# A change to a kernel

A Trainium2 kernel in raw Bass. Each change is traced through the code before it is run; then its result is given, and at the end why.

## The inputs

The reference program's inputs, by name, type and shape:

~~~text
L0_attn_x: float32 [1, 1024, 256]
L0_attn_Wq: float32 [256, 256]
L0_attn_bq: float32 [256]
L0_attn_Wk: float32 [256, 256]
L0_attn_bk: float32 [256]
L0_attn_Wv: float32 [256, 256]
L0_attn_bv: float32 [256]
L0_attn_Wo: float32 [256, 256]
L0_attn_bo: float32 [256]
L0_ffn_gate_w: float32 [16, 256]
L0_ffn_gate_b: float32 [16]
L0_ffn_w1: float32 [16, 176, 256]
L0_ffn_b1: float32 [16, 176]
L0_ffn_w2: float32 [16, 256, 176]
L0_ffn_b2: float32 [16, 256]
L0_ffn_w3: float32 [16, 176, 256]
L0_ffn_b3: float32 [16, 176]
L0_ffn_ws1: float32 [352, 256]
L0_ffn_bs1: float32 [352]
L0_ffn_ws2: float32 [256, 352]
L0_ffn_bs2: float32 [256]
L0_ffn_ws3: float32 [352, 256]
L0_ffn_bs3: float32 [352]
L1_attn_W_qkv: float32 [256, 3072]
L1_attn_W_out: float32 [2048, 256]
L1_attn_s: float32 [1, 8, 4]
L1_ffn_ln1_w: float32 [256]
L1_ffn_ln2_w: float32 [256]
L1_ffn_Wq: float32 [256, 256]
L1_ffn_Wk: float32 [256, 256]
L1_ffn_Wv: float32 [256, 256]
L1_ffn_Wo: float32 [256, 256]
L1_ffn_A: float32 [256, 16]
L1_ffn_B: float32 [16, 1024]
L1_ffn_W_in_base: float32 [1024, 256]
L1_ffn_W_up_base: float32 [1024, 256]
L1_ffn_W_down: float32 [256, 1024]
L2_attn_Wq: float32 [2048, 256]
L2_attn_Wk: float32 [2048, 256]
L2_attn_Wv: float32 [2048, 256]
L2_attn_Wg: float32 [2048, 256]
L2_attn_Wo: float32 [256, 2048]
L2_attn_Ws1: float32 [16, 256]
L2_attn_Ws2: float32 [1024, 16]
L2_attn_bs2: float32 [1024]
L2_attn_g_norm_weight: float32 [128]
L2_ffn_gate: float32 [256, 32]
L2_ffn_gate_up_proj: float32 [32, 256, 192]
L2_ffn_down_proj: float32 [32, 96, 256]
L3_attn_Wq: float32 [256, 256]
L3_attn_Wv: float32 [256, 256]
L3_attn_Wg: float32 [256, 256]
L3_attn_Wo: float32 [256, 256]
L3_attn_beta: float32 [16]
L3_attn_ln_g: float32 [256]
L3_attn_ln_b: float32 [256]
L3_ffn_gate_weight: float32 [16, 256]
L3_ffn_expert_bias: float32 [16]
L3_ffn_gate_proj: float32 [16, 128, 256]
L3_ffn_up_proj: float32 [16, 128, 256]
L3_ffn_down_proj: float32 [16, 256, 128]
L3_ffn_shared_gate: float32 [128, 256]
L3_ffn_shared_up: float32 [128, 256]
L3_ffn_shared_down: float32 [256, 128]
~~~

## The kernel

This version passes the check below. Parts that the changes do not touch are left out, as marked.

~~~python
import numpy as np
import concourse.bass as bass
from concourse import mybir
from contextlib import ExitStack
F32 = mybir.dt.float32
F32R = mybir.dt.float32r
BF16 = mybir.dt.bfloat16
ALU = mybir.AluOpType
ACT = mybir.ActivationFunctionType
AX = mybir.AxisListType
P = 128
T = 1024
# ... lines 13 to 15 left out
NH = T // HALF
TB = T // P
# ... lines 18 to 228 left out
def moe(nc, core, name, w_dram, n_chunks, n_ahead, kind=None, E=16, top_k=0, gate_w=None, bias_row=None, sel_w=None,
# ... lines 230 to 233 left out
    first = shared if routed else n_chunks
    with ExitStack() as ctx:
# ... lines 236 to 333 left out
        def plain(c):
            return not routed or (isinstance(c, int) and c < first)
# ... lines 336 to 361 left out
        def _(pe):
# ... lines 363 to 372 left out
            def down(k, slot, h):
                pe.wait_ge(hl_ready, k + 1)
                begin = isinstance(k, int) and k < 2
                for m in range(DC):
                    c0 = DN + m * P
                    for n, (w, x) in enumerate(((wh, hh), (wl, hh), (wh, hl))):
                        mm = pe.matmul(acc[m][h][:, :], w[:, slot, c0:c0 + P], x[:, h, :], start=begin and n == 0,
                                       stop=False, skip_group_check=True)
                mm.then_inc(y_done, 1)
            def gate_up(c, slot, h):
# ... lines 383 to 385 left out
                if routed and isinstance(c, int) and c == first + 1:
# ... lines 387 to 391 left out
            def spread_weights(c):
# ... lines 393 to 404 left out
                if b2_dram is not None:
                    pe.wait_ge(b2_split, 2)
                    for m in range(DC):
                        for h in range(NH):
                            for w in (b2h, b2l):
                                pe.matmul(acc[m][h][:, :], w[:, m * P:(m + 1) * P], cwr[:, half(h)], start=False,
                                          stop=False, skip_group_check=True)
            def products(c, i, slot):
                pe.wait_ge(w_split, c * 3 + 3)
                at_weights = routed and isinstance(c, int) and c == first
                after_weights = routed and isinstance(c, int) and c == first + 1
# ... lines 416 to 428 left out
        def _(act):
# ... lines 430 to 442 left out
            def high(c, h):
# ... lines 444 to 446 left out
                else:
                    act.wait_ge(h_ready, k - 2 * first + 1)
# ... lines 449 to 460 left out
            def rows(c, i, slot):
                act.wait_ge(w_split, c * 3 + 3)
                if routed and isinstance(c, int) and c == first:
# ... lines 464 to 474 left out
        def _(dve):
# ... lines 476 to 550 left out
            def times_weight(c, h):
                k = c * 2 + h
                dve.wait_ge(t_ready, k + 1)
                if isinstance(c, int) and c == first:
# ... lines 555 to 562 left out
            def rows(c, i, slot):
                if routed and isinstance(c, int) and c == first:
# ... lines 565 to 574 left out
                for h in range(NH):
# ... lines 576 to 580 left out
                    if routed and isinstance(c, int) and c == 0 and h == 1 and first > 1:
                        weigh()
                    low(c, h)
                if routed and isinstance(c, int) and c == 0 and first == 1:
                    weigh()
            if routed:
                scores()
                if not first:
# ... lines 589 to 597 left out
def gemm3(pe, out, wh, wl, xh, xl, first=True, last=True):
    n, total = 0, 3 * len(wh)
    for k in range(len(wh)):
        for w, x in ((wh[k], xh[k]), (wl[k], xh[k]), (wh[k], xl[k])):
            mm = pe.matmul(out, w, x, start=first and n == 0, stop=last and n == total - 1)
            n += 1
    return mm
def decay_attention(nc, core, w_dram, cols_dram, before):
    with ExitStack() as outer:
# ... lines 607 to 614 left out
        with ExitStack() as ctx:
# ... lines 616 to 624 left out
            def first_loads(sp):
                for j, (part, dram) in enumerate(srcs):
# ... lines 627 to 782 left out
        before(sync=first_loads, gpsimd=first_splits)
# ... lines 784 to 941 left out
def attend_causal(nc, core, name, qk, v, scale, masks_dram, before, sync, gpsimd):
# ... lines 943 to 946 left out
    NP = 12
    SLOTS = 3
    PLACES = ((0, 2), (1,), (0, 1), (2,))
    steps = [(w, kb) for w, (Q, h) in enumerate(UNITS) for kb in range(KEYS_OF[h])]
    visits = [(w, qb, s) for w, (Q, h) in enumerate(UNITS) for qb in range(4 * h, 4 * h + 4) for s in range(h + 1)]
    LAST_VISIT = [max(x for x, vi in enumerate(visits) if vi[0] == w) for w in range(len(UNITS))]
    LAST_STEP = [max(x for x, st in enumerate(steps) if st[0] == w) for w in range(len(UNITS))]
    def visits_by(g):
        return min(len(visits), (6, 7, 8, 10, 12, 14, 16)[g] if g < 7 else g + 10)
    after = [[] for _ in range(len(steps) + 6)]
# ... lines 957 to 970 left out
    for Q in range(2, QUADS):
        x = min(x for x, vi in enumerate(visits) if UNITS[vi[0]][0] == Q)
        first = min(g for g in range(len(steps)) if ("A", x) in after[g])
        for i in range(4):
            after[first - 3 + min(i, 2)].append(("P", 2 * Q + i // 2, i % 2))
    placed = [e for e in head if e[0] == "P"] + [e for es in after for e in es if e[0] == "P"]
    after = [[e for k in ("A", "MP", "DR") for e in es if e[0] in k] for es in after]
# ... lines 978 to 982 left out
    use = {e: u for u, e in enumerate(uses)}
    def width(g):
        w, kb = steps[g]
        h = UNITS[w][1]
        c0 = max(0, (kb - 4 * h) * P)
        return c0, HALF - c0, kb >= 4 * h
    with ExitStack() as ctx:
# ... lines 990 to 1021 left out
        def constants(pool):
# ... lines 1023 to 1025 left out
            for kind, places in enumerate(PLACES):
# ... lines 1027 to 1037 left out
        before(constants, sync=masks_in, gpsimd=masks, scalar=first_high, vector=first_low)
# ... lines 1039 to 1041 left out
        prob = sb("prob", [P, NP, HALF])
# ... lines 1043 to 1083 left out
        def _(pe):
# ... lines 1085 to 1126 left out
            def max_rows(w):
                wait_spare(pe, ("M", w))
                pe.wait_ge(m_steps, w + 1)
                ps = spare(("M", w))
                for i in range(8):
                    mm = pe.matmul(ps[:, i // 4, (i % 4) * P:(i % 4 + 1) * P], mpos[:, w % 2, i, :], nident[:, :],
                                   start=True, stop=True)
                mm.then_inc(a_ready, 1)
            def scores(g, p):
                w, kb = steps[g]
                Q, h = UNITS[w]
                c0, n, diag = width(g)
                if kb == 0 and p == 0:
# ... lines 1140 to 1143 left out
                for u in range(2):
                    t = 4 * g + 2 * p + u
                    rows = slice(64 * u, 64 * u + K)
                    mm = pe.matmul(core.bank[2 + t % 3][:, 0:n], kt[rows, 2 * (Q % SLOTS) + p, kb * P:(kb + 1) * P],
# ... lines 1148 to 1158 left out
            def values(g):
                w, kb = steps[g]
                Q, h = UNITS[w]
                c0, n, diag = width(g)
                if kb == 0 and w:
                    pe.wait_ge(ou_done, w)
                pe.wait_ge(p_ready, 4 * g + 4)
                for b in range(4):
                    mm = pe.matmul(core.bank[5][32 * b:32 * b + 32, c0:HALF], v[:, kb, 4 * Q + b, :],
                                   prob[:, (4 * g + b) % NP, 0:n], start=kb == 0, stop=kb == KEYS_OF[h] - 1,
                                   skip_group_check=True, tile_position=(0, 32 * b))
# ... lines 1170 to 1185 left out
            def others(events):
                for kind, x, *c in events:
                    if kind == "A":
                        maxima(x)
                    elif kind == "M":
                        max_rows(x)
# ... lines 1192 to 1210 left out
        def _(act):
# ... lines 1212 to 1228 left out
            for g in range(len(steps) + 6):
                if g < len(steps):
                    c0, n, diag = width(g)
                    for b in range(4):
                        t = 4 * g + b
                        if t >= NP:
                            act.wait_ge(av_done, (t - NP) // 4 + 1)
                        act.wait_ge(s_ready, t + 1)
                        act.activation(prob[:, t % NP, 0:n], core.bank[2 + t % 3][:, 0:n], ACT.Exp,
                                       scale=scale).then_inc(p_ready, 1)
                if 8 <= g < 10:
                    high(act, g - 6)
                for e in after[g]:
                    if e[0] == "P":
                        rounding(e[1], e[2])
                for w in range(len(UNITS)):
                    if LAST_STEP[w] + 1 == g:
                        act.wait_ge(av_done, g)
                        if w >= 2:
                            act.wait_ge(on_done, w - 1)
                        act.activation(ou[:, w % 2, :], core.bank[5][:, :], ACT.Copy).then_inc(ou_done, 1)
                    if LAST_STEP[w] + 4 == g:
                        act.wait_ge(r_steps, 2 * w + 2)
                        act.activation(rx[:, :, :, :], den[:, :, :].unsqueeze(3).to_broadcast([P, 4, 4, 32]),
                                       ACT.Copy).then_inc(rx_done, 1)
        @block.vector
        def _(dve):
            def maxima(x):
                w = visits[x][0]
                h = UNITS[w][1]
                qb, s, n, diag = seg(x)
                for p in range(2):
                    dve.wait_ge(a_ready, use["A", x, p] + 1)
                    dve.tensor_reduce(mseg[:, w % 2, 2 * p:2 * p + 2, qb % 4, s], spare(("A", x, p))[:, :, 0:n], AX.X,
                                      ALU.max).then_inc(a_read, 1)
                if LAST_VISIT[w] == x:
                    dve.wait_ge(a_read, 2 * x + 2)
                    if w >= 2:
                        dve.wait_ge(m_added, w - 1)
                    out = mpos[:, w % 2, :, 48:P:64].rearrange("p (a b) u -> p a u b", a=2)
                    got = mseg[:, w % 2, :, :, :].rearrange("p (a u) b s -> p a u b s", a=2)
                    for p in range(2):
                        step = dve.tensor_tensor(out[:, p], got[:, p, :, :, 0], got[:, p, :, :, h], ALU.max)
                    step.then_inc(m_steps, 1)
            def add_maxima(w):
                Q, h = UNITS[w]
                dve.wait_ge(a_ready, use["M", w] + 1)
                rows = qt[:, 2 * (Q % SLOTS):2 * (Q % SLOTS) + 2, half(h)]
                dve.tensor_tensor(rows, rows.bitcast(F32), spare(("M", w))[:, :, :], ALU.add).then_inc(m_added, 1)
            def invert(w):
                dve.wait_ge(a_ready, use["D", w] + 1)
                if w:
                    dve.wait_ge(rx_done, w)
                got = spare(("D", w))[:, 0, 16:HALF:32].rearrange("p (b a) -> p b a", b=4)
                dve.tensor_copy(den[:, :, :], got).then_inc(r_steps, 1)
                dve.wait_ge(r_steps, 2 * w + 1)
                dve.reciprocal(den[:, :, :], den[:, :, :]).then_inc(r_steps, 1)
            def scale_products(w):
                Q, h = UNITS[w]
                dve.wait_ge(a_ready, use["R", w] + 1)
                dve.wait_ge(ou_done, w + 1)
                dve.tensor_tensor(qk[:, Q, half(h)], ou[:, w % 2, :], spare(("R", w))[:, 0, :],
                                  ALU.mult).then_inc(on_done, 1)
            for kind, x, *_ in head:
                if kind == "A":
                    maxima(x)
                elif kind == "M":
                    add_maxima(x)
            for g in range(len(steps) + 6):
                for kind, x in [e for e in after[g] if e[0] in "AM"] + [e for e in after[g] if e[0] in "DR"]:
                    if kind == "A":
                        maxima(x)
                    elif kind == "M":
                        add_maxima(x)
                    elif kind == "D":
                        invert(x)
                    elif kind == "R":
                        scale_products(x)
            dve.wait_ge(on_done, len(UNITS))
def attend_window(nc, core, name, qk, k_dram, v, scale, groups, spread_dram, masks_dram, sink, before, sync, gpsimd):
# ... lines 1309 to 1315 stand in the diff
    BANDED = [(0, 0), (1, 0), (2, 0), (3, 0), (5, 1), (6, 1), (7, 1), (4, 0), (4, 1)]
    SEGS = [(OPEN[0], BANDED[0]), (BANDED[7],), (OPEN[1], BANDED[1]), (BANDED[8],)]
    SEGS += [(OPEN[x], BANDED[x]) for x in range(2, 7)]
    SEGS = [y for x in SEGS for y in x]
    GROUPS = [(0, 1), (2,), (3, 4), (5,), (6, 7), (8, 9), (10, 11), (12, 13), (14, 15)]
    HEAD = ((0, 1), (3, 4), (6, 7), (8, 9))
    LATE = (((2,), (5,), (10, 11)), ((12, 13), (14, 15)))
    FIRST = [k for g in HEAD for k in g] + [k for gs in LATE for g in gs for k in g]
    MW = 2 * P
    BAND = P + 64
# ... lines 1326 to 1332 stand in the diff
        return max(kb * P, h * HALF), min(kb * P + BAND, (h + 1) * HALF)
    def closed(i):
        lo, hi = band(*TILES[i])
        return lo < hi
    CLOSED = [i for i in range(len(TILES)) if closed(i)]
    order = [("A", 0, k) for g in HEAD for k in g] + [("M", 0)]
    for n in range(BATCHES + 1):
        for j in range(len(TILES) // 2):
            if n == 0 and j < 2:
                order += [("A", 0, k) for g in LATE[j] for k in g]
            if n == 0 and j == 2:
                order.append(("N", 0))
            if n + 1 < BATCHES:
                if j == 7:
                    order.append(("M", n + 1))
                order += [("A", n + 1, k) for g in groups_at(n, j) for k in g]
            if 0 < n and j in (1, 2, 4):
                order.append(({1: "D", 2: "T", 4: "R"}[j], n - 1))
    use = {key: u for u, key in enumerate(order)}
    def tile(n, i, a):
        return n * ROWS + i * PER + a
# ... lines 1354 to 1363 stand in the diff
        c_in, kn_in, prep, keys_out = sem("c_in"), sem("kn_in"), sem("prep"), sem("keys_out")
        band_closed = sem("band_closed")
        k0_in, k1_ones = (sem("k0_in0"), sem("k0_in1")), sem("k1_ones")
        q_in = [sem("q_in0"), sem("q_in1")]
        q_hi, q_lo, kn_steps, k1_act, k1_dve = sem("q_hi"), sem("q_lo"), sem("kn_steps"), sem("k1_act"), sem("k1_dve")
        a_ready, a_read, m_steps, m_rows, sinks = sem("a_ready"), sem("a_read"), sem("m_steps"), sem("m_rows"), sem("sinks")
        s_ready, p_ready, av_done, sum_done = sem("s_ready"), sem("p_ready"), sem("av_done"), sem("sum_done")
        ou_done, on_done, den_copied, r_steps, rx_done = sem("ou"), sem("on"), sem("den_copied"), sem("r_steps"), sem("rx")
        spread = sb("spread", [P, TB])
        open_ = sb("open", [P, BAND])
        mk_rows = sb("mk_rows", [P, 3 * P + 64], BF16)
        nident = sb("nident", [P, P])
        mpos = sb("mpos", [P, PER, 64], F32R)
        sk = sb("sk", [P, BATCHES * PER])
        sk8 = sb("sk8", [P, BATCHES * PER])
        st_q = sb("st_q", [P, PER, T])
        kn = sb("kn", [P, 2, PER, T], F32R)
        stage = sb("stage", [P, 2, HALF])
        mk_raw = stage[:, 0, 0:2 * MW].rearrange("p (u m) -> p u m", u=2)
        mk_rows_raw = stage[:, 1, 0:3 * P + 64]
        def load_queries(sp, n, a):
            for r in range(4):
                r0 = 64 * (r % 2) + 32 * a
                sp.dma_start(st_q[32 * r:32 * r + 32, a, :], qk[r0:r0 + 32, n, :]).then_inc(q_in[a], 16)
        def first_in(sp, written):
            sp.dma_start(mk_raw[:, :, :], masks_dram[:, 0:2 * MW].rearrange("p (u m) -> p u m", u=2)).then_inc(c_in, 16)
            sp.dma_start(mk_rows_raw, masks_dram[:, 2 * MW:2 * MW + 3 * P + 64]).then_inc(c_in, 16)
            sp.dma_start(spread[:, :], spread_dram).then_inc(c_in, 16)
            sp.dma_start(sk[:, :], sink.partition_broadcast(P)).then_inc(c_in, 16)
            written(sp, 0)
            for a in range(PER):
                load_queries(sp, 0, a)
            written(sp, NQ)
            for a in range(PER):
                for r in range(4):
                    r0 = 64 * (r % 2) + 32 * a
                    sp.dma_start(core.xn[32 * r:32 * r + 32, a, :], qk[r0:r0 + 32, NQ, :]).then_inc(k0_in[a], 16)
            for G in range(1, groups):
                written(sp, NQ + G)
                sp.dma_start(k_dram[G], qk[:, NQ + G, :]).then_inc(keys_out, 16)
        def constants(pool, written):
            pool.wait_ge(c_in, 64)
            pool.tensor_scalar(open_[:, :], mk_raw[:, 0, 0:BAND], 1e30, None, ALU.add).then_inc(prep, 1)
            pool.tensor_scalar(mk_rows[:, :], mk_rows_raw, 1.0, None, ALU.mult).then_inc(prep, 1)
            pool.memset(mpos[:, :, :].bitcast(F32), 0.0).then_inc(prep, 1)
            pool.tensor_scalar(sk8[:, :], sk[:, :], 1.0 / scale, None, ALU.mult).then_inc(prep, 1)
            pool.tensor_scalar(nident[:, :], core.ident[:, :], -1.0, None, ALU.mult).then_inc(prep, 1)
        def first_keys(dve, written):
            for a in range(PER):
                dve.wait_ge(k0_in[a], 64)
                dst, st = kn[:, 0, a, :], core.xn[:, a, :]
                dve.tensor_copy(dst, st).then_inc(kn_steps, 1)
                dve.wait_ge(kn_steps, 2 * a + 1)
                dve.tensor_tensor(dst[MR[a]], st[MR[a]], dst[MR[a]].bitcast(F32), ALU.subtract).then_inc(kn_steps, 1)
        before(sync=first_in, gpsimd=constants, vector=first_keys)
        mseg = sb("mseg", [P, PER, TB, NH])
        mrow = sb("mrow", [P, PER, TB])
        esink = sb("esink", [P, 2, PER, TB])
        den = sb("den", [P, TB, PER])
        dsum = sb("dsum", [P, HALF])
        prob = sb("prob", [P, 10, HALF])
        ql = sb("ql", [P, 2, PER, T], F32R)
        k1 = sb("k1", [P, PER, T], F32R)
        QA = (core.xh, core.xl)
        st_k = qk[:, NQ + 3, :]
        slot_of = [stage[:, x, :] for x in range(2)] + [prob[:, x, :] for x in range(10)] + [qk[:, NQ + 2, half(x)] for x in range(2)]
        sum_of = [qk[:, NQ, :], qk[:, NQ + 1, :], core.xn[:, 0, :]]
        sum_of = [m.rearrange("p (a q) -> p a q", a=PER) for m in sum_of]
        rx = core.xn[:, 1, :].rearrange("p (t a d) -> p t a d", t=TB, a=PER)
        ones = core.ones_r[:, 0:32].bitcast(F32)
        ring = (core.pair[0], core.pair[3])
        block = ctx.enter_context(nc.Block())
        def spare(key):
            return ring[use[key] % 2]
        def reads(n, k):
            return n * len(SEGS) + (k if n else FIRST.index(k)) + 1
        def rows_of(n, kind="M"):
            return PER * (n + (n > 0 or kind == "N"))
        def steps_of(n, kind="M"):
            return 2 * (n + (n > 0 or kind == "N"))
        def wait_spare(pe, key):
            u = use[key] - 2
            if u < 0:
                return
            kind, n = order[u][0], order[u][1]
            if kind == "A":
                pe.wait_ge(a_read, reads(n, order[u][2]))
            elif kind in "MN":
                pe.wait_ge(m_rows, rows_of(n, kind) + PER)
            elif kind == "D":
                pe.wait_ge(den_copied, n + 1)
            elif kind == "T":
                pe.wait_ge(r_steps, 2 * n + 1)
            else:
                pe.wait_ge(on_done, n + 1)
        def wait_weights(eng, n, i, a):
            eng.wait_ge(p_ready, tile(n, i, a) + 1)
            if closed(i):
                eng.wait_ge(band_closed, (n * len(CLOSED) + CLOSED.index(i)) * PER + a + 1)
        def queries_low(eng, n, a):
            eng.wait_ge(q_hi, PER * (n + 1) + a + 1 if n else PER * NH)
            eng.tensor_tensor(ql[HI[a], n % 2, a, :], st_q[HI[a], a, :], QA[n % 2][HI[a], a, :].bitcast(F32),
                              ALU.subtract).then_inc(q_lo, 1)
        @block.sync
        def _(sp):
            def keys(G, a):
                sp.wait_ge(kn_steps, G * 4 + 2 * a)
                if G == 1 and not a:
                    sp.wait_ge(keys_out, 16 * (groups - 1))
                for r in range(4):
                    r0 = 64 * (r % 2) + 32 * a
                    sp.dma_start(st_k[32 * r:32 * r + 32], k_dram[G, r0:r0 + 32, :]).then_inc(kn_in, 16)
            def queries(n):
                for a in range(PER):
                    sp.wait_ge(q_lo, (n - 1) * PER + a + 1)
                    load_queries(sp, n, a)
            queries(1)
            for n in range(BATCHES):
                G = n // 4 + 1
                if n % 4 in (1, 2) and G < groups:
                    keys(G, n % 4 - 1)
                if n + 2 < BATCHES:
                    queries(n + 2)
            sp.wait_ge(kn_steps, 4 * groups)
            sync(sp)
        @block.gpsimd
        def _(pool):
            for a in range(PER):
                one = core.ones_r[MR[a], 0:1].bitcast(F32).to_broadcast([64, T])
                pool.tensor_tensor(k1[MR[a], a, :], one, one, ALU.mult).then_inc(k1_ones, 1)
# ... lines 1494 to 1512 stand in the diff
            pool.wait_ge(s_ready, ROWS * (BATCHES - 1))
            gpsimd(pool)
        @block.tensor
        def _(pe):
            def maxima(n, k):
                qb, s = SEGS[k]
                G = n // 4
                if n == 0:
                    pe.wait_ge(q_hi, PER * (1 + qb // 4))
                elif k == 0:
                    pe.wait_ge(q_hi, PER * (n + 2))
                    if n % 4 == 0:
                        pe.wait_ge(kn_steps, G * 4 + 4)
                wait_spare(pe, ("A", n, k))
                ps = spare(("A", n, k))
                lo, hi = masked(k)
                for a in range(PER):
                    mm = pe.matmul(ps[:, a, :], QA[n % 2][HI[a], a, qb * P:(qb + 1) * P],
                                   kn[HI[a], G % 2, a, half(s)], start=True, stop=lo >= hi, tile_position=(64 * a, 0))
                if lo >= hi:
                    mm.then_inc(a_ready, 1)
            def masked(k):
                qb, s = SEGS[k]
                return max((qb + 1) * P - BAND, s * HALF), min((qb + 1) * P, (s + 1) * HALF)
            def mask_maxima(n, k):
                qb, s = SEGS[k]
                lo, hi = masked(k)
                if lo >= hi:
                    return
                ps = spare(("A", n, k))
                for c in range((lo - (qb + 1) * P + BAND) // 64, 3):
                    c0 = (qb + 1) * P - BAND + 64 * c
                    if c0 >= hi:
                        continue
                    for a in range(PER):
                        mm = pe.matmul(ps[:, a, c0 - s * HALF:c0 - s * HALF + 64], mk_rows[HI[a], c * P:(c + 1) * P],
                                       mk_rows[HI[a], 3 * P:3 * P + 64], start=False, stop=c0 + 64 == hi,
                                       tile_position=(64 * a, 0))
                mm.then_inc(a_ready, 1)
            def max_rows(n, kind="M"):
                wait_spare(pe, (kind, n))
                pe.wait_ge(m_steps, steps_of(n, kind) + 2)
                ps = spare((kind, n))
                for a in range(PER):
                    mm = pe.matmul(ps[MR[a], 0, 0:P], mpos[:, a, :].bitcast(F32), nident[:, :], start=True, stop=True,
                                   tile_position=(0, 64 - 64 * a))
                mm.then_inc(a_ready, 1)
            def scores(n, i, a):
                h, kb = TILES[i]
                G = n // 4
                t = tile(n, i, a)
                bank = core.bank[2 + t % 3]
                if i == 0:
                    pe.wait_ge(m_rows, rows_of(n) + a + 1)
                    pe.wait_ge(q_lo, PER * n + a + 1)
                if n == 0 and i == TB:
                    pe.wait_ge(m_rows, rows_of(n, "N") + a + 1)
                if i == 0 and a == 0:
                    if n == 0:
                        pe.wait_ge(k1_ones, PER)
                    if n % 4 == 0:
                        pe.wait_ge(k1_act, G + 1)
                        pe.wait_ge(k1_dve, G + 1)
                if t >= 3:
                    pe.wait_ge(p_ready, t - 2)
                keys = slice(kb * P, (kb + 1) * P)
                pe.matmul(bank[:, :], kn[:, G % 2, a, keys], QA[n % 2][:, a, half(h)], start=True, stop=False)
                pe.matmul(bank[:, :], k1[:, a, keys], ql[:, n % 2, a, half(h)], start=False,
                          stop=True).then_inc(s_ready, 1)
# ... lines 1582 to 1594 stand in the diff
                pe.wait_ge(sum_done, 26 * (n + 1))
                ps = spare(("D", n))
                for a in range(PER):
                    for h in range(NH):
                        r = 32 * (2 * a + h)
                        pe.matmul(ps[r:r + 32, 0, :], ones, sum_of[(2 * n + h) % 3][:, a, :], start=True,
                                  stop=h < NH - 1, tile_position=(0, r))
                for a in range(PER):
                    r = 32 * (2 * a + NH - 1)
                    wait_weights(pe, n, len(TILES) - 1, a)
                    mm = pe.matmul(ps[r:r + 32, 0, :], ones, slot_of[tile(n, len(TILES) - 1, a) % NP], start=False,
                                   stop=True, tile_position=(0, r))
                mm.then_inc(a_ready, 1)
            def sums_to_columns(n):
                wait_spare(pe, ("T", n))
                pe.wait_ge(den_copied, n + 1)
                ps = spare(("T", n))
                for b in range(4):
                    mm = pe.transpose(ps[:, 0, b * P:(b + 1) * P], dsum[:, b * P:(b + 1) * P], core.ident[:, :])
                mm.then_inc(a_ready, 1)
            def spread_inverse(n):
                wait_spare(pe, ("R", n))
                pe.wait_ge(rx_done, n + 1)
                ps = spare(("R", n))
                for b in range(TB):
                    mm = pe.transpose(ps[:, b // 4, (b % 4) * P:(b % 4 + 1) * P],
                                      rx[:, b, :, :].rearrange("p a d -> p (a d)"), core.ident[:, :])
                mm.then_inc(a_ready, 1)
            def visit(n, ks):
                for k in ks:
                    maxima(n, k)
                for k in ks:
                    mask_maxima(n, k)
            for ks in HEAD:
                visit(0, ks)
            max_rows(0)
            for n in range(BATCHES + 1):
                for j in range(len(TILES) // 2):
                    groups_now = groups_at(n, j) if n + 1 < BATCHES else []
                    if j == 0 and 0 < n and (n % 4 == 0 or n == BATCHES):
                        values(n - 1, 7)
                    if n < BATCHES:
                        for i in (2 * j, 2 * j + 1):
                            scores(n, i, 0)
                            scores(n, i, 1)
                        if n == 0 and j < 2:
                            for ks in LATE[j]:
                                visit(0, ks)
                        if n == 0 and j == 2:
                            max_rows(0, "N")
                        if j == 7 and n + 1 < BATCHES:
                            max_rows(n + 1)
                        for ks in groups_now[0:1]:
                            visit(n + 1, ks)
                        if j:
                            values(n, j - 1)
                        elif 0 < n and n % 4:
                            values(n - 1, 7)
                        for ks in groups_now[1:]:
                            visit(n + 1, ks)
                    if n and j == 1:
                        sums_over_keys(n - 1)
                    if n and j == 2:
                        sums_to_columns(n - 1)
                    if n and j == 4:
                        spread_inverse(n - 1)
        @block.scalar
        def _(act):
            def first_queries_high():
                for h in range(NH):
                    for a in range(PER):
                        act.wait_ge(q_in[a], 64)
                        act.activation(QA[0][:, a, half(h)], st_q[:, a, half(h)], ACT.Copy).then_inc(q_hi, 1)
            def queries_high(n):
                for a in range(PER):
                    act.wait_ge(q_in[a], 64 * (n + 1))
                    if n >= 2:
                        act.wait_ge(s_ready, ROWS * (n - 1))
                    act.activation(QA[n % 2][:, a, :], st_q[:, a, :], ACT.Copy).then_inc(q_hi, 1)
            def keys_again(G):
# ... lines 1675 to 1678 left out
            def weights(n, i, a):
                t = tile(n, i, a)
                if t >= NP:
                    act.wait_ge(av_done, t - NP + 1)
                    was, r = divmod(t - NP, ROWS)
                    if summed_by_tensor(r // PER):
                        act.wait_ge(a_ready, use["D", was] + 1)
                    else:
                        act.wait_ge(sum_done, sums(t - NP))
                act.wait_ge(s_ready, t + 1)
                act.activation(slot_of[t % NP], core.bank[2 + t % 3][:, :], ACT.Exp, scale=scale).then_inc(p_ready, 1)
# ... lines 1690 to 1703 left out
            for n in range(BATCHES + 1):
                for j in range(len(TILES) // 2):
                    if n and j == 1:
                        take_products(n - 1, 1)
                    if n < BATCHES and j == 5:
                        take_products(n, 0)
                    if n < BATCHES:
# ... lines 1711 to 1719 left out
                                       ACT.Copy).then_inc(rx_done, 1)
                    if n == 0 and j == 3:
                        sink_weights(0)
                    if n + 1 < BATCHES and j == 7:
                        sink_weights(n + 1)
                if n % 4 == 3 and n + 1 < BATCHES:
                    keys_again(n // 4 + 1)
                if n + 2 < BATCHES:
                    queries_high(n + 2)
        @block.vector
        def _(dve):
            def split_keys(G, a):
                dve.wait_ge(kn_in, 128 * (G - 1) + 64 * a + 64)
                if G >= 2:
                    dve.wait_ge(s_ready, ROWS * 4 * (G - 1))
                dst = kn[:, G % 2, a, :]
                dve.tensor_copy(dst, st_k).then_inc(kn_steps, 1)
                dve.wait_ge(kn_steps, G * 4 + 2 * a + 1)
                dve.tensor_tensor(dst[MR[a]], st_k[MR[a]], dst[MR[a]].bitcast(F32), ALU.subtract).then_inc(kn_steps, 1)
            def keys_again(G):
                dve.wait_ge(s_ready, ROWS * 4 * G)
                dve.tensor_copy(k1[HI[1], 1, :], kn[HI[1], G % 2, 1, :].bitcast(F32)).then_inc(k1_dve, 1)
            def maxima(n, k):
                qb, s = SEGS[k]
                dve.wait_ge(a_ready, use["A", n, k] + 1)
                dve.tensor_reduce(mseg[:, :, qb, s], spare(("A", n, k))[:, :, :], AX.X, ALU.max).then_inc(a_read, 1)
            def blocks(n, kind):
                return slice(0, TB) if n else slice(0, TB // NH) if kind == "M" else slice(TB // NH, TB)
            def close_bands(n, j):
                for i in (2 * j, 2 * j + 1):
                    if not closed(i):
                        continue
                    h, kb = TILES[i]
                    lo, hi = band(h, kb)
                    for a in range(PER):
                        t = tile(n, i, a)
                        part = slot_of[t % NP][:, lo - h * HALF:hi - h * HALF]
                        dve.wait_ge(p_ready, t + 1)
                        dve.tensor_tensor(part, part, open_[:, lo - kb * P:hi - kb * P], ALU.min).then_inc(band_closed, 1)
            def row_maxima(n, kind="M"):
                b = blocks(n, kind)
                count = b.stop - b.start
                dve.wait_ge(a_read, len(SEGS) * (n + 1) if n or kind == "N" else sum(len(g) for g in HEAD))
                if n:
                    dve.wait_ge(sinks, PER * n)
                dve.tensor_tensor(mrow[:, :, b], mseg[:, :, b, 0], mseg[:, :, b, 1], ALU.max).then_inc(m_steps, 1)
                dve.wait_ge(m_steps, steps_of(n, kind) + 1)
                low = sk8[:, n * PER:(n + 1) * PER].unsqueeze(2).to_broadcast([P, PER, count])
                dve.tensor_tensor(mpos[:, :, b], mrow[:, :, b], low, ALU.max).then_inc(m_steps, 1)
            def max_rows(n, kind="M"):
                b = blocks(n, kind)
                count = b.stop - b.start
                dve.wait_ge(a_ready, use[kind, n] + 1)
                ps = spare((kind, n))
                for a in range(PER):
                    dve.tensor_tensor(ql[MR[a], n % 2, a, b.start * P:b.stop * P].rearrange("p (t q) -> p t q", q=P),
                                      ps[MR[a], 0, 0:P].unsqueeze(1).to_broadcast([64, count, P]),
                                      spread[MR[a], b].unsqueeze(2).to_broadcast([64, count, P]),
                                      ALU.mult).then_inc(m_rows, 1)
            def invert(n):
                dve.wait_ge(a_ready, use["T", n] + 1)
                dve.wait_ge(sinks, PER * (n + 1))
                if n:
                    dve.wait_ge(rx_done, n)
                got = spare(("T", n))[:, 0, :].rearrange("p (b a h r) -> p h b a r", b=4, a=PER, h=NH)
                for_sink = esink[:, n % 2, :, :].rearrange("p a (h b) -> p h b a", h=NH)
                dve.tensor_tensor(den[:, :, :].rearrange("p (h b) a -> p h b a", h=NH), got[:, :, :, :, 0], for_sink,
                                  ALU.add).then_inc(r_steps, 1)
                dve.wait_ge(r_steps, 2 * n + 1)
                dve.reciprocal(den[:, :, :], den[:, :, :]).then_inc(r_steps, 1)
            def scale_products(n):
                dve.wait_ge(a_ready, use["R", n] + 1)
                dve.wait_ge(ou_done, 2 * n + 2)
                dve.tensor_tensor(qk[:, n, :], qk[:, n, :], spare(("R", n))[:, :, :].rearrange("p h q -> p (h q)"),
                                  ALU.mult).then_inc(on_done, 1)
            for ks in HEAD:
                for k in ks:
                    maxima(0, k)
            row_maxima(0)
            max_rows(0)
# ... lines 1800 to 1812 stand in the diff
                                maxima(0, k)
                    if n == 0 and j == 2:
                        row_maxima(0, "N")
                        max_rows(0, "N")
                    if n + 1 < BATCHES:
                        for ks in groups_at(n, j):
                            for k in ks:
                                maxima(n + 1, k)
                    if n + 1 < BATCHES and j == 1:
                        for a in range(PER):
                            queries_low(dve, n + 1, a)
                    if n % 4 in (1, 2) and G < groups and j == 7:
                        split_keys(G, n % 4 - 1)
                    if n and j == 2:
                        invert(n - 1)
                    if n and j == 4:
                        scale_products(n - 1)
                if n % 4 == 3 and n + 1 < BATCHES:
                    keys_again(G)
def out_product(nc, core, name, on, n_chunks, w_dram, bias, dst, add_x, before, room=None):
    with ExitStack() as ctx:
        sem = lambda n: nc.alloc_semaphore(f"{name}_{n}")
        sb = lambda n, shape, dt=F32: ctx.enter_context(nc.sbuf_tensor(f"{name}_{n}", shape, dt))
        SLOTS = 4 if n_chunks == 4 else 2
        w_in = [sem(f"w_in{x}") for x in range(SLOTS)]
        raw_free, w_split, oh_ready, ol_ready, y_done, y_half, added, b_in = map(
            sem, ("raw_free", "w_split", "oh", "ol", "y", "yh", "added", "b_in"))
        bc = sb("bc", [P, DC]) if bias is not None else None
        if room is None:
            raw, wh, wl = sb("raw", [P, SLOTS, D]), sb("wh", [P, SLOTS, D], F32R), sb("wl", [P, SLOTS, D], F32R)
        else:
            raw, wh, wl = room
        def split_weights(pool, c, i, slot):
            pool.wait_ge(w_in[slot], i * 16 + 16)
            core.pool_copy(pool, wh[:, slot, :], raw[:, slot, :]).then_inc(w_split, 1)
            pool.wait_ge(w_split, c * 2 + 1)
            pool.tensor_tensor(wl[:, slot, :], raw[:, slot, :], wh[:, slot, :].bitcast(F32),
                               ALU.subtract).then_inc(w_split, 1)
            pool.wait_ge(w_split, c * 2 + 2)
            pool.sem_inc(raw_free, 1)
        def first_loads(sp):
            for c in range(SLOTS):
                sp.dma_start(raw[:, c, :], w_dram[c]).then_inc(w_in[c], 16)
            if bias is not None:
                sp.dma_start(bc[:, :], bias).then_inc(b_in, 16)
        def first_splits(pool):
            for c in range(SLOTS):
                split_weights(pool, c, 0, c)
            if bias is not None:
                pool.wait_ge(b_in, 16)
        before(sync=first_loads, gpsimd=first_splits)
        oh = sb("ohi", [P, 2, T], F32R)
        ol = sb("olo", [P, 2, T], F32R)
        block = ctx.enter_context(nc.Block())
        def chunks(eng, body):
            for c in range(2):
                body(c, 0, c)
            if n_chunks > 4:
                with eng.Fori(0, (n_chunks - 4) // 2) as i:
                    for slot in range(2):
                        body(i * 2 + (2 + slot), i + 1, slot)
            for c in range(n_chunks - 2, n_chunks):
                body(c, c // 2, c % 2)
        if n_chunks > SLOTS:
            @block.sync
            def _(sp):
                with sp.Fori(0, (n_chunks - SLOTS) // SLOTS) as i:
                    for slot in range(SLOTS):
                        c = i * SLOTS + (SLOTS + slot)
                        sp.wait_ge(raw_free, i * SLOTS + (slot + 1))
                        sp.dma_start(raw[:, slot, :], w_dram[c]).then_inc(w_in[slot], 16)
            @block.gpsimd
            def _(pool):
                with pool.Fori(0, (n_chunks - SLOTS) // SLOTS) as i:
                    for slot in range(SLOTS):
                        c = i * SLOTS + (SLOTS + slot)
                        pool.wait_ge(y_done, i * SLOTS + (slot + 1))
                        split_weights(pool, c, i + 1, slot)
        @block.scalar
        def _(act):
# ... lines 1893 to 1921 left out
        def _(pe):
            def product(c, i, slot):
# ... lines 1924 to 1926 left out
                for h in range(NH):
                    pe.wait_ge(ol_ready, c * 2 + (h + 1))
                    for m in range(DC):
                        for n, (w, x) in enumerate(((wh, oh), (wl, oh), (wh, ol))):
                            mm = pe.matmul(core.bank[DC * h + m][:, :], w[:, w_slot, m * P:(m + 1) * P],
                                           x[:, slot, half(h)], start=begin and n == 0, stop=end and n == 2,
                                           skip_group_check=True)
# ... lines 1934 to 1959 left out
    bank_of, nth, emptying, before = {}, {}, {}, {}
# ... lines 1961 to 2736 left out
        before=lambda **ahead: norm(nc, core, "n3f", core.x, True, core.eps5, **ahead))
# ... lines 2738 to 2742 left out
        before=lambda **ahead: norm(nc, core, "n2f", core.x, True, core.eps5, **ahead))
# ... lines 2744 to 2747 left out
def small_attention(nc, core, name, a, key, on, dst, tables, v_bias, add_x, before, added=None):
# ... lines 2749 to 2759 left out
def layer1_attention(nc, core, a):
    with nc.sbuf_tensor("a1_qk", [P, 20, T], F32) as qk:
# ... lines 2762 to 2847 left out
        before=lambda **ahead: norm(nc, core, "n0f", core.x, True, core.eps5, **ahead))
# ... lines 2849 to 2879 left out
def expert_order(E, H, shared):
    each = P // E
    p = np.arange(P)
    own = [(p // each) * H + c * each + p % each for c in range(H // each)]
# ... lines 2884 to 2905 left out
def lay_out(inp):
# ... lines 2907 to 2978 left out
    E, H = 16, 176
# ... lines 2980 to 3010 left out
    E, H = 32, 96
# ... lines 3012 to 3020 left out
    E, H = 16, 128
# ... lines 3022 to 3040 left out
~~~

## The check

Each version is built for the chip and then run in the instruction-level simulator with its race detector on. The run must end, and the outputs must be finite and agree with the reference within bounds. A version can fail by a data race, a semaphore race, a deadlock, NaN or inf, wrong values, a read of memory that it has not written, or a refusal by the build. The simulator fills memory that was never written with NaN and refuses most reads of bytes that still belong to an earlier tile. The race detector takes semaphore waits and drains, with what follows from them, as order. Queue order serves between TensorE's matmuls and transposes, except in the row-tile case below; on another engine it does not order a compute instruction's write after an earlier compute instruction's read, whatever the distance. It also counts as data races, when nothing orders them, two engines on one PSUM bank and 32-partition quadrant, reads included; two matmuls from different row tiles of one tiling mode into one bank and quadrant; and two Pool instructions in which different Q7 cores both read or both write the same 16 partitions, the cores being counted from each operand's start partition. A wait on an engine's compute instruction covers its earlier compute instructions. Most reads of SBUF or PSUM bytes last written under another tensor's name are refused, padding included.

## Change 1, to the kernel above

~~~diff
--- before.py
+++ after.py
@@ -1309,7 +1309,7 @@
     NQ = 16
     PER = 2
     BATCHES = groups * 4
-    TILES = [(h, kb) for h in range(NH) for kb in range(TB)]
+    TILES = [(0, kb) for kb in (0, 4, 1, 5, 2, 6, 3, 7)] + [(1, kb) for kb in (4, 3, 5, 0, 6, 1, 7, 2)]
     ROWS = len(TILES) * PER
     NP = 14
     OPEN = [(0, 1), (1, 1), (2, 1), (3, 1), (5, 0), (6, 0), (7, 0)]
@@ -1326,7 +1326,7 @@
     HI = (slice(0, 64), slice(64, P))
     MR = (slice(64, P), slice(0, 64))
     def groups_at(n, j):
-        each = (1, 1, 2, 2, 1, 1, 1, 0) if n else (0, 0, 2, 2, 2, 2, 1, 0)
+        each = (1, 1, 2, 2, 2, 1, 0, 0) if n else (0, 0, 2, 2, 3, 2, 0, 0)
         g0 = sum(each[:j])
         return GROUPS[g0:g0 + each[j]]
     def band(h, kb):
@@ -1354,10 +1354,10 @@
     def sums(t):
         n, r = divmod(t, ROWS)
         i, a = divmod(r, PER)
-        h, kb = TILES[i]
-        return n * 26 + h * 14 + ((kb - 1) * PER + a + 1 if kb else a + 1)
+        h, p = divmod(i, TB)
+        return n * 26 + h * 14 + ((p - 1) * PER + a + 1 if p else a + 1)
     def summed_by_tensor(i):
-        return TILES[i] == (NH - 1, TB - 1)
+        return i == len(TILES) - 1
     with ExitStack() as ctx:
         sem = lambda n: nc.alloc_semaphore(f"{name}_{n}")
         sb = lambda n, shape, dt=F32: ctx.enter_context(nc.sbuf_tensor(f"{name}_{n}", shape, dt))
@@ -1494,19 +1494,20 @@
             for a in range(PER):
                 queries_low(pool, 0, a)
             for n in range(BATCHES):
-                for i, (h, kb) in enumerate(TILES):
-                    if not kb or summed_by_tensor(i):
+                for i in range(len(TILES)):
+                    h, p = divmod(i, TB)
+                    if not p or summed_by_tensor(i):
                         continue
                     for a in range(PER):
                         t = tile(n, i, a)
                         m = 2 * n + h
                         out = sum_of[m % 3][:, a, :]
-                        first = slot_of[(t - PER) % NP] if kb == 1 else out
-                        if kb == 1 and m >= 3:
+                        first = slot_of[(t - PER) % NP] if p == 1 else out
+                        if p == 1 and m >= 3:
                             pool.wait_ge(a_ready, use["D", (m - 3) // 2] + 1)
-                        if kb > 1:
+                        if p > 1:
                             pool.wait_ge(sum_done, sums(t - PER))
-                        if kb == 1:
+                        if p == 1:
                             wait_weights(pool, n, i - 1, a)
                         wait_weights(pool, n, i, a)
                         pool.tensor_tensor(out, first, slot_of[t % NP], ALU.add).then_inc(sum_done, 1)
@@ -1582,13 +1583,14 @@
             def values(n, j):
                 for i in (2 * j, 2 * j + 1):
                     h, kb = TILES[i]
+                    p = i % TB
                     for a in range(PER):
                         t = tile(n, i, a)
-                        if kb == 0 and a == 0 and 2 * n + h:
+                        if p == 0 and a == 0 and 2 * n + h:
                             pe.wait_ge(ou_done, 2 * n + h)
                         wait_weights(pe, n, i, a)
                         pe.matmul(core.bank[5][64 * a:64 * a + 64, :], v[:, kb, 2 * (n // 4) + a, :],
-                                  slot_of[t % NP], start=kb == 0, stop=kb == TB - 1, skip_group_check=True,
+                                  slot_of[t % NP], start=p == 0, stop=p == TB - 1, skip_group_check=True,
                                   tile_position=(0, 64 * a)).then_inc(av_done, 1)
             def sums_over_keys(n):
                 wait_spare(pe, ("D", n))
@@ -1800,13 +1802,14 @@
             for n in range(BATCHES + 1):
                 G = n // 4 + 1
                 for j in range(len(TILES) // 2):
+                    if n + 1 < BATCHES and j == 7:
+                        max_rows(n + 1)
                     if j and n < BATCHES:
                         close_bands(n, j - 1)
                     elif not j and n:
                         close_bands(n - 1, 7)
-                    if n + 1 < BATCHES and j == 7:
+                    if n + 1 < BATCHES and j == 6:
                         row_maxima(n + 1)
-                        max_rows(n + 1)
                     if n == 0 and j < 2:
                         for ks in LATE[j]:
                             for k in ks:
~~~

### Trace

**Step 1. Hunks in order.**
1. `TILES` becomes an interleaved list: (0,kb) for 0,4,1,5,2,6,3,7, then (1,kb) for 4,3,5,0,6,1,7,2.
2. `groups_at` redistributes the nine maxima groups over j. This moves the ring order and `a_ready` numbering.
3. `sums` and `summed_by_tensor` use position p instead of kb (`sum_done`, prob slots).
4. The Pool adds use p (`sum_of`, `slot_of`, `sum_done`).
5. `values` uses p for start, stop and the `ou_done` wait (bank 5).
6. On DVE, `max_rows(n + 1)` moves ahead of `close_bands` at j=7, and `row_maxima(n + 1)` moves to j=6 (`mseg`, `mrow`, `mpos`, `ql`).

**Step 2. Is the new list a permutation that keeps h = i // 8?** The first eight entries are h=0 with kb {0..7}, and the last eight are h=1 with {4,3,5,0,6,1,7,2}, all eight keys. So `divmod(i, TB)` gives the same h as `TILES[i]`. In `scores`, `if n == 0 and i == TB` guards the first h=1 tile, i=8, so the "N" rows are still awaited before the second query half is used. All of `kn` and `k1` is ready at i=0 through `k1_ones`, `k1_act` and `k1_dve`, whatever the kb.

**Step 3. Does the `band_closed` count agree between writer and readers?** With `band` = max(128kb, 512h) to min(128kb+192, 512(h+1)):
- h=0: kb 0..3 are closed (kb=3 is 384..512), and kb=4 is 512..512, empty.
- h=1: kb=3 is 512..576, closed; kb 4..7 are closed; kb=2 is 512..448, empty.

`CLOSED` is therefore i = 0,2,4,6,8,9,10,12,14, nine entries. `close_bands` walks j, i, a upward and increments once per a. The wait `(n * len(CLOSED) + CLOSED.index(i)) * PER + a + 1` gives 9 for i=8, a=0, and the writer has made 8 increments before it. They agree. The slice of `open_` for (1,3) is 128..192, inside its 192 columns.

**Step 4. Sums.** Pool skips p=0 and i=15, so h=0 gives 7×2=14 adds and h=1 gives 6×2=12, total 26. That matches `pe.wait_ge(sum_done, 26 * (n + 1))`.
- First: i=1, a=0, `first = slot_of[(t - PER) % NP]` is the i=0 slot, and both tiles get `wait_weights`. `sums` is 1.
- Middle: i=9, a=1 gives 14+0+2=16, the sixteenth add.
- Last: i=14, a=1 gives 14+10+2=26.

For p>1 the wait is `sums(t - PER)`, the previous add of the same a, so the in-place read of `out` is ordered. Tile i=15 enters through the last matmuls of `sums_over_keys`. Its key is now kb=2, not closed, and `wait_weights` then needs only `p_ready`, which is right because nothing rewrites that slot. Could `sum_of` be overwritten early? At m=3 the p==1 wait is for D(0), which reads buffers 0 and 1; m=4 also waits for D(0), and m=5 for D(1). Ordered.

**Step 5. Slot reuse.** `weights` waits `av_done >= t - NP + 1` and then either D or `sum_done`. The matmul behind `av_done` waited for `band_closed`, so the DVE min precedes the overwrite. A p=0 tile maps to `a + 1`, the add that consumes it. All three readers or writers are covered.

**Step 6. `values`.** At i=0 and i=8, `start=p == 0`; at i=7 and 15, `stop`. The `ou_done` wait uses 2n+h at those points. The a halves write partitions 0..63 and 64..127, different quadrants, so as the Trainium skill's PSUM page says, one start does not clear the other's bits. `v[:, kb, ...]` still uses kb, matching the key block of the score tile. Accumulation order alone changes.

**Step 7. Group totals.** For n>0: 1+1+2+2+2+1 = 9; n=0: 2+2+3+2 = 9. All groups are done by j=5. `order`, PE and DVE all call `groups_at`, so the use numbers stay consistent. Does the ring still get freed?
- At n=0, j=4, the groups are (6,7), (8,9), (10,11). PE visits the first, runs `values(0, 3)`, then the others. DVE closes band pair 3 before its maxima at j=4, so `values` is not stuck behind a reader.
- At n≥1, j=4, R follows two groups. At j=5, group (14,15): key 14 takes the slot two uses back, an A; key 15 takes R's, waiting `on_done`. DVE issues `scale_products(n - 1)` at j=4, before those maxima.
- M(n+1) at j=7 takes the slot of A(14), freed by `a_read`. The next A(n+2,1) takes M's slot and waits `m_rows`, which DVE gives at j=7 of n.

**Step 8. Can `row_maxima(n + 1)` at j=6 wait forever or read early?** Its wait is `a_read` ≥ 16(n+2). By the end of DVE's j=5 all of n+1's reductions are issued, so it is met and covers all of `mseg`. The second wait is `sinks` ≥ 2(n+1), met by `sink_weights(n)`: at n=0 by ACT's j=3, later by j=7 of n-1. It also protects `mpos` where ACT reads it; the body of `sink_weights` is left out. On PE, `mpos` was last read for M(n), or N at n=0; DVE waited on that matmul's `a_ready` in the earlier `max_rows`. At n=1, `steps_of` gives 4 after M0 and N0, and the next step is 5. Correct.

**Step 9. Can `max_rows(n + 1)` ahead of `close_bands(n, 6)` form a cycle?** It waits for PE's M at j=7, behind scores i=14 and 15. The last, t=31, needs `p_ready` 29, tile 28. Tile 28 reuses tile 14's slot (i=7): `values(n, 3)` at PE j=4 and the Pool add of i=7. Those need bands up to i=7, whose last closed one is i=6, done at DVE j=4. PE also passed `values(n, 5)` at j=6, needing i=10, closed by `close_bands(n, 5)` at j=6, before `row_maxima`. PE's M needs `m_steps` from DVE's j=6. Only after M does PE reach `values(n, 6)`, which needs band 12, and DVE closes it right after `max_rows`. ACT's tiles 29..31 need tile 17, i=8: `values(n, 4)` and the i=9 add, with bands 8 and 9 closed at j=5. No cycle among the printed lines.

**Step 10. Writes moved by `max_rows`.** It writes `ql[MR[a], (n+1) % 2]`, last read by scores(n-1). The wait on M's `a_ready` covers earlier PE instructions, so that read is over. The next `mseg` write, maxima(n+2) at j=0, follows this same wait, and PE had waited for `m_steps` first, so `row_maxima(n + 1)` has finished reading. That closes the DVE write after read, which queue order would not.

**Step 11. Tail.** At n=BATCHES-1 both moved calls are skipped. At n=BATCHES, j=0, `close_bands(n - 1, 7)` closes i=14 before PE's `values(n - 1, 7)` can finish, and Pool's last add follows. No new operand, dtype or allocation appears.

**Step 12. Weighing.** No fault is found in the printed lines. Unseen ACT lines (`sink_weights`, `take_products`) leave some risk. The riskiest new access is `row_maxima(n + 1)` writing `mrow` and `mpos` at j=6, closed by `dve.wait_ge(sinks, PER * n)` and the earlier `max_rows` wait on `a_ready`. The forecast is that it passes.

Verdict before the run: it passes the check (chance of passing: 88 in 100).

### Result

The version passed the check. It also gave the right result on a Trainium2 chip.

## Why change 1 passed

A near version deadlocked:

~~~text
DeadlockException: Deadlock detected!
simulate(): machine quiescent with 8 timeline(s) still parked — deadlock:
  Core 0: DVE waits for an instruction of its own.
  The program has branches, so an instruction said to be still to come may never run.
  Core 0: DVE is stuck at I-14516 (EventSemaphore, just before kernel.py:1767): a1h_a_read (Sem129) is 30 and must be >= 32. DVE I-14521 (TensorReduce, kernel.py:1747) would add 1, but comes 3 instructions after this wait, on the same engine; 225 more instructions would add to it.
[cut]
~~~

From that version to this one:

~~~diff
--- before.py
+++ after.py
@@ -1327,5 +1327,5 @@
     MR = (slice(64, P), slice(0, 64))
     def groups_at(n, j):
-        each = (1, 1, 2, 2, 2, 1, 0, 0) if n else (0, 0, 2, 2, 2, 2, 1, 0)
+        each = (1, 1, 2, 2, 2, 1, 0, 0) if n else (0, 0, 2, 2, 3, 2, 0, 0)
         g0 = sum(each[:j])
         return GROUPS[g0:g0 + each[j]]
~~~

The riskiest edit moves `row_maxima(n + 1)` to `j == 6`. There it runs before the `maxima(n + 1, k)` loop of the same trip on DVE's own queue. Its wait, `len(SEGS) * (n + 1)` with n + 1 passed in, is 16(n + 2): 32 at n=0. So all nine groups must be reduced by the end of j=5.

The line that keeps this right is `each = (1, 1, 2, 2, 2, 1, 0, 0) if n else (0, 0, 2, 2, 3, 2, 0, 0)`. Both tuples sum to nine and are zero at j=6 and j=7. At n=0, j=4 takes (6, 7), (8, 9), (10, 11) and j=5 takes (12, 13), (14, 15), so `a_read` reaches 16 + 16 = 32.

The near version's n=0 tuple, `(0, 0, 2, 2, 2, 2, 1, 0)`, leaves (14, 15) to j=6. Then only 16 + 14 = 30 reductions precede the wait. The message says the same: `a1h_a_read` "is 30 and must be >= 32", and the next addition, DVE I-14521, comes later on the same engine.

The deciding rule is in the code and the message: a wait on an in-order queue cannot be met by an instruction behind it. Before the change the wait stood at j=7, after the j=6 reductions, which protected it.

The trace in hindsight. Step 8 decided it, with step 7's totals: "By the end of DVE's j=5 all of n+1's reductions are issued". Recounted, that is 32 at n=0, exactly the required value, and the near version's 30 shows what a group left at j=6 costs. Step 12 named the writes to `mrow` and `mpos` as the riskiest access, closed by the `sinks` wait and the earlier `a_ready` wait; the near run points to the `a_read` wait, which step 8 had closed. Step 8's remark on ACT reading `mpos`, and the doubt about `sink_weights` and `take_products`, rested on left-out lines. The passing run shows no fault there in the simulator, and the chip run gave the right result.

To carry over. When a wait on a count is moved earlier in an engine's own queue, recount for every trip, the first included, how many of the counted increments that same engine issues before it. Here both schedule tuples had to change along with the wait, since the old ones, for n=0 and for later n, each left one group at j=6.
